# A change to a kernel

A Trainium2 kernel in raw Bass. Each change is traced through the code before it is run; then its result is given, and at the end why.

## The inputs

From the reference program:

~~~python
kernel_name = 'mk_seq_postln_d1_jaxref_r4_5794e5'
~~~

The reference program's inputs, by name, type and shape:

~~~text
L0_attn_x: float32 [16, 512, 256]
L0_attn_w_in: float32 [768, 256]
L0_attn_w_out: float32 [256, 256]
L0_ffn_wf: float32 [256, 256]
L0_ffn_uf: float32 [256, 256]
L0_ffn_bf: float32 [256]
L0_ffn_wi: float32 [256, 256]
L0_ffn_ui: float32 [256, 256]
L0_ffn_bi: float32 [256]
L0_ffn_wc: float32 [256, 256]
L0_ffn_uc: float32 [256, 256]
L0_ffn_bc: float32 [256]
L0_ffn_wo: float32 [256, 256]
L0_ffn_uo: float32 [256, 256]
L0_ffn_bo: float32 [256]
L0_ffn_in_c: float32 [256]
~~~

## The kernel

This version passes the check below. Parts that the changes do not touch are left out, as marked.

~~~python
import numpy as np
import concourse.bass as bass
from concourse import mybir
from contextlib import ExitStack
B, S, E = 16, 512, 256
H = 16
D = E // H
WIN = 128
NB = S // WIN
KC = E // 128
QUADS = H // 4
EPS = 1e-5
MASKED = -1e30
ROWS_Q = ((0, 0, 2), (2 * D, 0, 1))
ROWS_K = ((0, 0, 1), (D, 0, 2))
ROW_TILE = 3 * D
N_TILES = 8
ROW_BIAS = ROW_TILE + N_TILES
ROW_MAX = ROW_BIAS + 2
K_MAXIMA = ROW_MAX
K_SCORES = ROW_MAX + 1
PITCH = D + 1
VCOLS = H * PITCH + 16
STACK_DMAS = 8
MAXROW_DMAS = 2
def build(nc, x, xt, w_in, w_out, w_gates, u_gates, b_gates, w_o, u_o, b_o, in_c, pos_bias, tile_rows, out):
    F32, F32R, BF16 = mybir.dt.float32, mybir.dt.float32r, mybir.dt.bfloat16
    ACT, ALU, AX = mybir.ActivationFunctionType, mybir.AluOpType, mybir.AxisListType
    ctx = ExitStack()
    with ctx:
        def sb(name, shape, dt=F32):
            return ctx.enter_context(nc.sbuf_tensor(name, shape, dt))
        def sem(name):
            return ctx.enter_context(nc.semaphore(name))
        Win = sb("Win", [128, 2, KC, 3 * E], F32R)
        Wout = sb("Wout", [128, 2, KC, E], F32R)
        Wg = sb("Wg", [128, 2, KC, 3 * E], F32R)
        Ug = sb("Ug", [128, 2, KC, 3 * E], F32R)
        Wo = sb("Wo", [128, 2, KC, E], F32R)
        Uo = sb("Uo", [128, 2, KC, E], F32R)
        Qs = sb("Qs", [128, H // 2, S], F32R)
        Ks = sb("Ks", [128, H // 2, S], F32R)
        qk_parts = sb("qk_parts", [128, 2, 2, 2, S], F32R)
        Vp = sb("Vp", [128, NB, VCOLS])
        Pt = sb("Pt", [128, 4, 2 * S])
# ... lines 46 to 49 left out
        ctx_raw = sb("ctx_raw", [128, S])
# ... lines 51 to 53 left out
        x_res = sb("x_res", [128, NB, E])
        y = sb("y", [128, NB, E])
        stats = sb("stats", [128, NB, 6])
        mean_var = sb("mean_var", [128, NB, 2])
        var_eps = sb("var_eps", [128, NB])
        rstd = sb("rstd", [128, NB])
        x1T = sb("x1T", [128, 2, KC, S], F32R)
        gate = sb("gate", [128, 3, S])
        c2 = sb("c2", [128, KC, S])
        cT = sb("cT", [128, 2, KC, S], F32R)
        cu = sb("cu", [128, 2, NB, E], F32R)
        bias_raw = sb("bias_raw", [128, 3, KC])
        bias_half = sb("bias_half", [128, 2, KC])
        inc_sb = sb("inc_sb", [128, KC])
        bo_sb = sb("bo_sb", [128, E])
        minus_half = sb("minus_half", [128, NB])
        ident = sb("ident", [128, 128])
        ident_bf = sb("ident_bf", [128, 128], BF16)
        ident_r = sb("ident_r", [128, 128], F32R)
        mask = sb("mask", [128, 2, S], BF16)
        pos_raw = sb("pos_raw", [H, S])
        pos_parts = sb("pos_parts", [H, 2, S], F32R)
        tiles_raw = sb("tiles_raw", [N_TILES, 2, S])
        tiles_r = sb("tiles_r", [N_TILES, 2, S], F32R)
        banks = [ctx.enter_context(nc.psum_tensor(f"bank{i}", [128, S], F32)) for i in range(8)]
        MX, SC, CTX = banks[0:2], banks[2:4], banks[4]
        X, Y, Z = banks[5:8]
        x_hidden = gate[:, :, :]
        parts2 = (x1T, oT)
        ring = (x_res[:, :, :], y[:, :, :], o_tok[:, :, :],
                xt_raw[:, :, :].rearrange("p a b -> p (a b)").rearrange("p (n e) -> p n e", n=NB))
        x1_dram = nc.dram_tensor("x1_dram", [B, S, E], F32).ap()
        parts_dram = nc.dram_tensor("parts_dram", [2, 2, H // 2, 2, D, S], F32).ap()
        tok = "(n p) e -> p n e"
        weights_in, small_in, pos_in = sem("weights_in"), sem("small_in"), sem("pos_in")
        weights2_in = sem("weights2_in")
        xt_in, xres_in, x1_out, x1_in = sem("xt_in"), sem("xres_in"), sem("x1_out"), [sem(f"x1_in{i}") for i in range(4)]
        parts_out = [sem(f"parts_out{c}") for c in range(2)]
        stacked = [sem(f"stacked{c}") for c in range(2)]
        maxrow = [sem(f"maxrow{g}") for g in range(QUADS)]
        posrow = sem("posrow")
        out_sem = [sem("out0"), sem("out1")]
        const_ready, const_step, mem_ready, w_hi, w_lo, c_init = (
            sem("const_ready"), sem("const_step"), sem("mem_ready"), sem("w_hi"), sem("w_lo"), sem("c_init"))
        pos_split = sem("pos_split")
        waits_passed = sem("waits_passed")
        bias_ready = sem("bias_ready")
        mx_ready, sc_ready, mt_ready, pv_ready, ct_ready, v_ready, qk_ready, ot_ready, op_ready, xt_ready, f_ready = (
# ... lines 102 to 106 left out
        red_done, rden_done, o_done, qklo_done, otlo_done, y_done, stat_done, mv_done, x1_done = (
            sem(n) for n in ("red_done", "rden_done", "o_done", "qklo_done", "otlo_done", "y_done",
                             "stat_done", "mv_done", "x1_done"))
        x1lo_done, fc_done, c_done, clo_done, xlo_done = (
            sem(n) for n in ("x1lo_done", "fc_done", "c_done", "clo_done", "xlo_done"))
        masked_done, vareps_done, rstd_done = sem("masked_done"), sem("vareps_done"), sem("rstd_done")
        cu_ready, cu_sum, cuhi_done, culo_done = sem("cu_ready"), sem("cu_sum"), sem("cuhi_done"), sem("culo_done")
        t2_ready, t2hi, t2lo, o2_ready, h_done, z_done, st2, mv2, ve2, rs2, fin2 = (
            sem(n) for n in ("t2_ready", "t2hi", "t2lo", "o2_ready", "h_done", "z_done", "st2", "mv2", "ve2", "rs2", "fin2"))
        block = ctx.enter_context(nc.Block())
        own_wait = (nc.gpsimd.engine, nc.sync.engine)
        def real(t):
            return not isinstance(t, int) or 0 <= t < B
        def wait(eng, s, per, t, k):
            if isinstance(t, int):
                if t < 0:
                    return
                k, t = (per, B - 1) if t >= B else (k, t)
                if per * t + k <= 0:
                    return
            eng.wait_ge(s, per * t + k)
            if not isinstance(t, int) and eng.engine in own_wait:
                stand_alone(eng)
        def stand_alone(eng):
            eng.sem_inc(waits_passed, 1)
        def before(t, g):
            return (t, g - 1) if g else (t - 1, QUADS - 1)
# ... lines 134 to 139 left out
        def steps(eng, step, last=B):
            step(0, 0, 0)
            step(1, 0, 1)
            rounds = (last - 2) // 4
            with eng.Fori(0, rounds) as r:
                for i in range(4):
                    step(4 * r + (2 + i), r + (2 + i) // 4, (2 + i) % 4)
            for t in range(4 * rounds + 2, B):
                step(t, t // 4, t % 4)
        @block.sync
        def _(sp):
            v = "(c p) n -> p c n"
            w_stage = Pt[:, :, :].rearrange("p a b -> p (a b)")
            sp.dma_start(w_stage[:, 0:1536].rearrange("p (c n) -> p c n", c=KC), w_in.rearrange(v, p=128)).then_inc(weights_in, 16)
            sp.dma_start(xt_raw[:, :, :], xt[0].rearrange("(c p) s -> p c s", p=128)).then_inc(xt_in, 16)
            sp.dma_start(w_stage[:, 1536:2048].rearrange("p (c n) -> p c n", c=KC), w_out.rearrange(v, p=128)).then_inc(weights_in, 16)
            sp.dma_start(w_stage[:, 2048:3584].rearrange("p (c n) -> p c n", c=KC), w_gates.rearrange(v, p=128)).then_inc(weights_in, 16)
            sp.dma_start(w_stage[:, 3584:4096].rearrange("p (c n) -> p c n", c=KC), w_o.rearrange(v, p=128)).then_inc(weights_in, 16)
            sp.dma_start(gate[:, :, :].rearrange("p a b -> p (a b)").rearrange("p (c n) -> p c n", c=KC),
                         u_gates.rearrange(v, p=128)).then_inc(weights2_in, 16)
            sp.dma_start(ctx_raw[:, :].rearrange("p (c n) -> p c n", c=KC), u_o.rearrange(v, p=128)).then_inc(weights2_in, 16)
            sp.dma_start(pos_raw[:, :], pos_bias).then_inc(pos_in, 16)
            sp.dma_start(tiles_raw[:, :, :], tile_rows).then_inc(pos_in, 16)
            sp.dma_start(bias_raw[:, :, :], b_gates).then_inc(small_in, 16)
            sp.dma_start(inc_sb[:, :], in_c).then_inc(small_in, 16)
            sp.dma_start(bo_sb[:, :], b_o).then_inc(small_in, 16)
            sp.wait_ge(pos_split, 2)
            sp.wait_ge(mem_ready, 3)
            for par in range(2):
                for part in range(2):
                    r = 64 * par + ROW_BIAS + part
                    for b in range(H // 2):
                        h = 2 * b + par
                        sp.dma_start(Ks[r:r + 1, b, :].bitcast(F32), pos_parts[h:h + 1, part, :].bitcast(F32)).then_inc(posrow, 16)
            for par in range(2):
                for b in range(H // 2):
                    r = 64 * par + ROW_TILE
                    for which, dst in enumerate((Qs, Ks)):
                        sp.dma_start(dst[r:r + N_TILES, b, :].bitcast(F32), tiles_r[:, which, :].bitcast(F32)).then_inc(posrow, 16)
            def parts_to_dram(t, c):
                wait(sp, stacked[c], 16 * STACK_DMAS, t - 1, 16 * STACK_DMAS)
                for which in range(2):
                    wait(sp, qklo_done, 4, t, 2 * c + which + 1)
                    for part in range(2):
                        sp.dma_start(parts_dram[c, which, :, part, :, :],
                                     qk_parts[:, c, which, part, :].bitcast(F32)).then_inc(parts_out[c], 16)
            def stack(t, c):
                wait(sp, sc_ready, 32, t - 1, 16 * c + 16)
                wait(sp, parts_out[c], 64, t, 64)
                for which, (dst, groups) in enumerate(((Qs, ROWS_Q), (Ks, ROWS_K))):
                    src = parts_dram[c, which].rearrange("(b o) l d s -> o (l d) b s", o=2)
                    for odd in range(2):
                        for r, part, n in groups:
                            sp.dma_start(dst[64 * odd + r:64 * odd + r + n * D, 4 * c:4 * c + 4, :].bitcast(F32),
                                         src[odd, part * D:(part + n) * D, :, :]).then_inc(stacked[c], 16)
# ... lines 195 to 200 left out
            def iteration(t):
                if real(t + 1):
                    wait(sp, xlo_done, 1, t, 1)
                    sp.dma_start(xt_raw[:, :, :], xt[t + 1].rearrange("(c p) s -> p c s", p=128)).then_inc(xt_in, 16)
                if real(t - 1):
                    wait(sp, y_done, 2, t - 2, 2)
                    sp.dma_start(x_res[:, :, :], x[t - 1].rearrange(tok, p=128)).then_inc(xres_in, 16)
                if real(t):
                    max_to_stack(t, 0)
                    parts_to_dram(t, 1)
                    stack(t, 1)
                    max_to_stack(t, 1)
                if real(t - 1):
                    wait(sp, x1_done, 4, t - 1, 4)
                    sp.dma_start(x1_dram[t - 1].rearrange(tok, p=128), y[:, :, :]).then_inc(x1_out, 16)
                if real(t):
                    if real(t + 1):
                        parts_to_dram(t + 1, 0)
                    max_to_stack(t, 2)
                    if real(t + 1):
                        stack(t + 1, 0)
                    max_to_stack(t, 3)
            parts_to_dram(0, 0)
            stack(0, 0)
            iteration(0)
            iteration(1)
# ... lines 227 to 233 left out
            def load(t, i):
                sp.dma_start(ring[i], x1_dram[t].rearrange(tok, p=128)).then_inc(x1_in[i], 16)
            def move(t, rnd, i):
                if not isinstance(t, int) or t + 4 < B:
                    sp.wait_ge(z_done, t + 1)
                    stand_alone(sp)
                    load(t + 4, i)
                sp.wait_ge(fin2, 4 * t + 4)
                stand_alone(sp)
                sp.dma_start(out[t].rearrange(tok, p=128), Pt[:, i % 2, :].rearrange("p (n e) -> p n e", n=NB)).then_inc(out_sem[i % 2], 16)
            for i in range(4):
                load(i, i)
            steps(sp, move, B - 4)
            sp.wait_ge(out_sem[0], 16 * B // 2)
            sp.wait_ge(out_sem[1], 16 * B // 2)
        @block.gpsimd
        def _(pool):
            gp = nc.gpsimd
            gp.memset(ident[:, :], 0.0).then_inc(const_step, 1)
            gp.memset(mask[:, :, :], 0.0).then_inc(const_step, 1)
            gp.memset(minus_half[:, :], -0.5).then_inc(const_step, 1)
            pool.wait_ge(const_step, 3)
            gp.affine_select(out=ident[:, :], in_=ident[:, :], compare_op=ALU.not_equal, fill=1.0, base=0,
                             pattern=[[-1, 128]], channel_multiplier=1).then_inc(const_step, 1)
            m4 = mask[:, :, :].rearrange("p a (b c) -> p (a b) c", c=256)
            gp.affine_select(out=m4[:, :, 128:256], in_=m4[:, :, 128:256], compare_op=ALU.is_ge, fill=MASKED, base=0,
                             pattern=[[0, 4], [-1, 128]], channel_multiplier=1).then_inc(const_step, 1)
            gp.affine_select(out=m4[:, 1:4, 0:128], in_=m4[:, 1:4, 0:128], compare_op=ALU.is_ge, fill=MASKED, base=0,
                             pattern=[[0, 3], [1, 128]], channel_multiplier=-1).then_inc(const_step, 1)
            gp.memset(m4[:, 0, 0:128], MASKED).then_inc(const_step, 1)
            pool.wait_ge(const_step, 7)
            gp.tensor_copy(ident_bf[:, :], ident[:, :]).then_inc(const_ready, 1)
            gp.tensor_copy(ident_r[:, :], ident[:, :]).then_inc(const_ready, 1)
            def window(t, g, hh):
                p4 = Pt[:, hh, :].rearrange("p (j c) -> p j c", c=256)
                wait(pool, exp_done, 32, t, 8 * g + 2 * hh + 2)
                gp.affine_select(out=p4[:, :, 0:128], in_=p4[:, :, 0:128], compare_op=ALU.is_ge, fill=0.0, base=0,
                                 pattern=[[0, 4], [1, 128]], channel_multiplier=-1)
                gp.affine_select(out=p4[:, 0:3, 128:256], in_=p4[:, 0:3, 128:256], compare_op=ALU.is_ge, fill=0.0, base=0,
                                 pattern=[[0, 3], [-1, 128]], channel_multiplier=1).then_inc(masked_done, 1)
            def inverse_std(t):
                wait(pool, mv_done, 4, t, 4)
                gp.tensor_scalar(var_eps[:, :], mean_var[:, :, 1], EPS, None, ALU.add).then_inc(vareps_done, 1)
                wait(pool, vareps_done, 1, t, 1)
                wait(pool, x1_done, 4, t - 1, 4)
                gp.tensor_tensor(rstd[:, :], var_eps[:, :], minus_half[:, :], ALU.pow).then_inc(rstd_done, 1)
            def iteration(t):
                for g in range(QUADS):
                    pt, pg = before(t, g)
                    if real(pt):
                        for hh in range(4):
                            window(pt, pg, hh)
                    if g == 1 and real(t - 1):
                        inverse_std(t - 1)
            iteration(0)
            iteration(1)
            with pool.Fori(2, B - 1) as t:
                iteration(t)
            iteration(B - 1)
            iteration(B)
            def second(t):
                pool.wait_ge(mv2, 4 * t + 4)
                stand_alone(pool)
                gp.tensor_scalar(var_eps[:, :], mean_var[:, :, 1], EPS, None, ALU.add).then_inc(ve2, 1)
                pool.wait_ge(ve2, t + 1)
                stand_alone(pool)
                gp.tensor_tensor(rstd[:, :], var_eps[:, :], minus_half[:, :], ALU.pow).then_inc(rs2, 1)
            with pool.Fori(0, B) as t:
                second(t)
        @block.scalar
        def _(act):
            sc = nc.scalar
            w_stage = Pt[:, :, :].rearrange("p a b -> p (a b)")
            act.wait_ge(pos_in, 32)
            sc.activation(tiles_r[:, :, :], tiles_raw[:, :, :], ACT.Copy).then_inc(pos_split, 1)
            sc.activation(pos_parts[:, 0, :], pos_raw[:, :], ACT.Copy).then_inc(w_hi, 1)
            act.wait_ge(weights_in, 64)
            act.wait_ge(weights2_in, 32)
            for dst, src in ((Win, w_stage[:, 0:1536]), (Wout, w_stage[:, 1536:2048]), (Wg, w_stage[:, 2048:3584]),
                             (Wo, w_stage[:, 3584:4096]), (Ug, gate[:, :, :].rearrange("p a b -> p (a b)")),
                             (Uo, ctx_raw[:, :])):
                sc.activation(dst[:, 0, :, :].rearrange("p a b -> p (a b)"), src, ACT.Copy).then_inc(w_hi, 1)
            def x_hi(t):
                wait(act, xt_in, 16, t, 16)
                wait(act, v_ready, 2, t - 1, 2)
                sc.activation(xT[:, 0, :, :], xt_raw[:, :, :], ACT.Copy).then_inc(xhi_done, 1)
            def qk_hi(t, k, bank):
                if k % 2 == 0:
                    wait(act, parts_out[k // 2], 64, t - 1, 64)
                wait(act, qk_ready, 4, t, k + 1)
                sc.activation(qk_parts[:, k // 2, k % 2, 0, :], bank[:, :], ACT.Copy,
                              scale=float(D) ** -0.5 if k % 2 == 0 else 1.0).then_inc(qkhi_done, 1)
# ... lines 326 to 337 left out
            def max_row(t, g):
                pt, pg = before(t, g)
                wait(act, maxrow[pg], 16 * MAXROW_DMAS, pt, 16 * MAXROW_DMAS)
                wait(act, mt_ready, 4, t, g + 1)
                sc.activation(max_rows[:, :], CTX[0:16, 0:128], ACT.Copy, scale=-1.0).then_inc(maxrow_done, 1)
            def ctx_out(t, g):
                wait(act, pv_ready, 4, t, g + 1)
                wait(act, ct_ready, 4, t, g)
                sc.activation(ctx_raw[:, :], CTX[:, :], ACT.Copy).then_inc(ctx_done, 1)
# ... lines 347 to 356 left out
            def gates(t, k, bank):
                j, which = k // 3, k % 3
                wait(act, c_done, 2, t, j)
                wait(act, f_ready, 6, t, k + 1)
                if which < 2:
                    ins = sc.activation(gate[:, which, :], bank[:, :], ACT.Tanh, bias=bias_half[:, which, j:j + 1], scale=0.5)
                else:
                    ins = sc.activation(gate[:, which, :], bank[:, :], ACT.Tanh, bias=bias_raw[:, which, j:j + 1])
                ins.then_inc(gate_done, 1)
# ... lines 366 to 370 left out
            def iteration(t):
# ... lines 372 to 414 left out
                if p1: gates(t - 1, 2, Z)
                if now: exps(t, 2, 3)
                if now: max_row(t, 3)
                if p1: gates(t - 1, 3, X)
                if now: ctx_out(t, 2)
            act.wait_ge(bias_ready, 1)
            x_hi(0)
            act.wait_ge(c_init, 1)
            for j in range(KC):
                sc.activation(cT[:, 0, j, :], c2[:, j, :], ACT.Copy, scale=0.5).then_inc(w_hi, 1)
            act.wait_ge(w_lo, 7)
            qk_hi(0, 0, Y)
            qk_hi(0, 1, Z)
            iteration(0)
            iteration(1)
            with act.Fori(2, B - 1) as t:
                iteration(t)
# ... lines 432 to 443 left out
            def hidden(t, rnd, i):
                if not isinstance(t, int) or t + 1 < B:
                    hi2(t + 1, (i + 1) % 2)
                if not isinstance(t, int) or t >= 2:
                    act.wait_ge(z_done, t - 1)
                for a in range(2):
                    act.wait_ge(o2_ready, 2 * t + (a + 1))
                    sc.activation(Pt[:, 2 + i % 2, S * a:S * a + S], banks[4 + 2 * (i % 2) + a][:, :], ACT.Tanh).then_inc(h_done, 1)
            hi2(0, 0)
            steps(act, hidden)
        @block.vector
        def _(dve):
            ve = nc.vector
            def minus_hi(out_, in_, hi, scale=1.0):
                return ve.scalar_tensor_tensor(out_, in_, scale, hi.bitcast(F32), op0=ALU.mult, op1=ALU.subtract)
            w_stage = Pt[:, :, :].rearrange("p a b -> p (a b)")
            ve.memset(Qs[:, :, :].bitcast(F32), 1.0).then_inc(mem_ready, 1)
            ve.memset(Ks[:, :, :].bitcast(F32), 1.0).then_inc(mem_ready, 1)
            ve.memset(Vp[:, :, :], 1.0).then_inc(mem_ready, 1)
            ve.memset(c2[:, :, :], 2.0).then_inc(mem_ready, 1)
            dve.wait_ge(w_hi, 1)
            minus_hi(pos_parts[:, 1, :], pos_raw[:, :], pos_parts[:, 0, :]).then_inc(pos_split, 1)
            dve.wait_ge(small_in, 48)
            ve.tensor_scalar(bias_half[:, :, :], bias_raw[:, 0:2, :], 0.5, None, ALU.mult).then_inc(bias_ready, 1)
            dve.wait_ge(mem_ready, 4)
            for j in range(KC):
                ins = ve.tensor_scalar(c2[:, j, :], c2[:, j, :], inc_sb[:, j:j + 1], None, ALU.mult)
            ins.then_inc(c_init, 1)
            for n, (dst, src) in enumerate(((Win, w_stage[:, 0:1536]), (Wout, w_stage[:, 1536:2048]), (Wg, w_stage[:, 2048:3584]),
                                            (Wo, w_stage[:, 3584:4096]), (Ug, gate[:, :, :].rearrange("p a b -> p (a b)")),
                                            (Uo, ctx_raw[:, :]))):
                dve.wait_ge(w_hi, n + 2)
                minus_hi(dst[:, 1, :, :].rearrange("p a b -> p (a b)"), src,
                         dst[:, 0, :, :].rearrange("p a b -> p (a b)")).then_inc(w_lo, 1)
            def x_lo(t):
                wait(dve, xhi_done, 1, t, 1)
                minus_hi(xT[:, 1, :, :], xt_raw[:, :, :], xT[:, 0, :, :]).then_inc(xlo_done, 1)
            def qk_lo(t, k, bank):
                wait(dve, qkhi_done, 4, t, k + 1)
                minus_hi(qk_parts[:, k // 2, k % 2, 1, :], bank[:, :], qk_parts[:, k // 2, k % 2, 0, :],
                         float(D) ** -0.5 if k % 2 == 0 else 1.0).then_inc(qklo_done, 1)
            def maxima(t, g, hh):
                if hh == 0:
                    wait(dve, mt_ready, 4, t, g)
                for a in range(2):
                    wait(dve, mx_ready, 32, t, 8 * g + 2 * hh + a + 1)
                    at = 8 * (hh % 2) + 4 * (hh // 2) + 2 * a
                    ve.tensor_reduce(out=max_q[:, at:at + 2],
                                     in_=MX[a][:, :].rearrange("p (n k) -> p n k", n=2), axis=AX.X, op=ALU.max).then_inc(red_done, 1)
# ... lines 493 to 513 left out
            def statistics(t):
                for n in range(NB):
                    wait(dve, y_done, 2, t, n // 2 + 1)
                    ve.bn_stats(stats[:, n, :], y[:, n, :]).then_inc(stat_done, 1)
                for n in range(NB):
                    wait(dve, stat_done, 4, t, n + 1)
                    stand_alone(dve)
                    ve.bn_aggr(mean_var[:, n, :], stats[:, n, :]).then_inc(mv_done, 1)
            def layernorm(t):
                wait(dve, rstd_done, 1, t, 1)
                for n in range(NB):
                    ve.tensor_scalar(y[:, n, :], y[:, n, :], mean_var[:, n, 0:1], rstd[:, n:n + 1],
                                     ALU.subtract, ALU.mult).then_inc(x1_done, 1)
            def x1_lo(t, c, bank):
                wait(dve, x1hi_done, 2, t, c + 1)
                minus_hi(x1T[:, 1, c, :], bank[:, :], x1T[:, 0, c, :]).then_inc(x1lo_done, 1)
            def update(t, j):
                wait(dve, gate_done, 6, t, 3 * j + 3)
                if j == 0:
# ... lines 533 to 541 left out
            def iteration(t):
# ... lines 543 to 582 left out
                    normalise(t, 1, X)
                    maxima(t, 3, 1)
                    maxima(t, 3, 2)
                if p1: update(t - 1, 0)
                if now:
                    maxima(t, 3, 3)
            x_lo(0)
            for j in range(KC):
                dve.wait_ge(w_hi, 8 + j)
                minus_hi(cT[:, 1, j, :], c2[:, j, :], cT[:, 0, j, :], 0.5).then_inc(w_lo, 1)
            qk_lo(0, 0, Y)
            qk_lo(0, 1, Z)
            iteration(0)
            iteration(1)
            with dve.Fori(2, B - 1) as t:
                iteration(t)
# ... lines 599 to 609 left out
            def lo2(t, i):
                for c in range(KC):
                    dve.wait_ge(t2hi, 2 * t + (c + 1))
                    minus_hi(parts2[i][:, 1, c, :], banks[2 * i + c][:, :], parts2[i][:, 0, c, :]).then_inc(t2lo, 1)
            def finish(t, rnd, i):
                if not isinstance(t, int) or t + 1 < B:
                    lo2(t + 1, (i + 1) % 2)
                if not isinstance(t, int) or t >= 2:
                    dve.wait_ge(out_sem[i % 2], 16 * 2 * rnd + (16 if i >= 2 else 0))
                z = Pt[:, i % 2, :].rearrange("p (n e) -> p n e", n=NB)
                dve.wait_ge(h_done, 2 * t + 2)
                ve.tensor_tensor(z, Pt[:, 2 + i % 2, :].rearrange("p (n e) -> p n e", n=NB), ring[i], ALU.add).then_inc(z_done, 1)
                dve.wait_ge(z_done, t + 1)
                for n in range(NB):
                    ve.bn_stats(stats[:, n, :], z[:, n, :]).then_inc(st2, 1)
                for n in range(NB):
                    dve.wait_ge(st2, 4 * t + (n + 1))
                    stand_alone(dve)
                    ve.bn_aggr(mean_var[:, n, :], stats[:, n, :]).then_inc(mv2, 1)
                dve.wait_ge(rs2, t + 1)
                for n in range(NB):
                    ve.tensor_scalar(z[:, n, :], z[:, n, :], mean_var[:, n, 0:1], rstd[:, n:n + 1],
                                     ALU.subtract, ALU.mult).then_inc(fin2, 1)
            lo2(0, 0)
            steps(dve, finish)
        @block.tensor
        def _(pe):
            te = nc.tensor
            PASSES = ((0, 0), (0, 1), (1, 0))
# ... lines 639 to 644 left out
            def masked_scores(t, g, hh):
# ... lines 646 to 649 left out
                for a in range(2):
                    wait(pe, red_done, 32, t, 8 * g + 2 * hh + a - 1)
                    for n in (2 * a, 2 * a + 1):
                        lo = max(n - 1, 0) * WIN
                        width = (n + 1) * WIN - lo
                        end = 256 * (n % 2) + 256
                        te.matmul(MX[a][:, end - width:end], q[:, n * WIN:(n + 1) * WIN], k[:, lo:(n + 1) * WIN],
                                  start=(n % 2 == 0), stop=False, skip_group_check=True)
                    ins = te.matmul(MX[a][:, :], ident_bf[:, :], mask[:, a, :], start=False, stop=True, skip_group_check=True)
                    ins.then_inc(mx_ready, 1)
            def max_transpose(t, g):
                wait(pe, red_done, 32, t, 8 * g + 8)
                wait(pe, ctx_done, 4, t, g - 1)
                te.transpose(CTX[0:16, 0:128], max_q[:, :], ident[:, :]).then_inc(mt_ready, 1)
            def scores(t, g, hh):
                base, blk = head(g, hh)
# ... lines 666 to 697 left out
            def project_qk(t, k, bank):
                wait(pe, xlo_done, 1, t, 1)
                col = E * (k % 2) + 128 * (k // 2)
                product(bank[:, :], [(lambda a, c=c: Win[:, a, c, col:col + 128], lambda b, c=c: xT[:, b, c, :])
                                     for c in range(KC)], qk_ready)
# ... lines 703 to 732 left out
            def iteration(t):
# ... lines 734 to 833 left out
                if now:
                    values(t, 2, t)
            pe.wait_ge(const_ready, 2)
            pe.wait_ge(w_lo, 8)
            pe.wait_ge(posrow, 16 * 4 * H)
            project_qk(0, 0, Y)
            project_qk(0, 1, Z)
            iteration(0)
            iteration(1)
            with pe.Fori(2, B - 1) as t:
                iteration(t)
            iteration(B - 1)
# ... lines 846 to 882 left out
def kernel(L0_attn_x, L0_attn_w_in, L0_attn_w_out, L0_ffn_wf, L0_ffn_uf, L0_ffn_bf, L0_ffn_wi, L0_ffn_ui, L0_ffn_bi,
# ... lines 884 to 886 left out
    def rows(a):
        return np.ascontiguousarray(a)
    slopes = np.exp2(-(np.arange(H, dtype=np.float32) + 1.0) * 8.0 / H).astype(np.float32)
    positions = np.arange(S, dtype=np.float32) - S // 2
# ... lines 891 to 895 left out
    arrays = {
# ... lines 897 to 904 left out
        "u_o": rows(np.transpose(L0_ffn_uo)),
        "b_o": rows(np.broadcast_to(np.reshape(L0_ffn_bo, (1, E)), (128, E))),
        "in_c": rows(np.transpose(np.reshape(L0_ffn_in_c, (KC, 128)))),
        "pos_bias": -slopes[:, None] * positions[None, :],
        "tile_rows": tile_rows,
    }
    nc = bacc.Bacc("TRN2", target_bir_lowering=False, num_devices=1)
    args = [nc.dram_tensor(f"in_{n}", a.shape, mybir.dt.from_np(a.dtype), kind="ExternalInput").ap() for n, a in arrays.items()]
    result = nc.dram_tensor("result", (B, S, E), mybir.dt.float32, kind="ExternalOutput").ap()
# ... lines 914 to 917 left out
~~~

## The check

Each version is built for the chip and then run in the instruction-level simulator with its race detector on. The run must end, and the outputs must be finite and agree with the reference within bounds. A version can fail by a data race, a semaphore race, a deadlock, NaN or inf, wrong values, a read of memory that it has not written, or a refusal by the build. The simulator fills memory that was never written with NaN and refuses most reads of bytes that still belong to an earlier tile.

## Change 1, to the kernel above

~~~diff
--- before.py
+++ after.py
@@ -54,9 +54,9 @@
         x_res = sb("x_res", [128, NB, E])
         y = sb("y", [128, NB, E])
         stats = sb("stats", [128, NB, 6])
-        mean_var = sb("mean_var", [128, NB, 2])
+        mean_var = sb("mean_var", [128, 2, NB, 2])
         var_eps = sb("var_eps", [128, NB])
-        rstd = sb("rstd", [128, NB])
+        rstd = sb("rstd", [128, 2, NB])
         x1T = sb("x1T", [128, 2, KC, S], F32R)
         gate = sb("gate", [128, 3, S])
         c2 = sb("c2", [128, KC, S])
@@ -70,7 +70,7 @@
         ident = sb("ident", [128, 128])
         ident_bf = sb("ident_bf", [128, 128], BF16)
         ident_r = sb("ident_r", [128, 128], F32R)
-        mask = sb("mask", [128, 2, S], BF16)
+        mask = sb("mask", [128, 2, 2, 32], BF16)
         pos_raw = sb("pos_raw", [H, S])
         pos_parts = sb("pos_parts", [H, 2, S], F32R)
         tiles_raw = sb("tiles_raw", [N_TILES, 2, S])
@@ -82,20 +82,21 @@
         parts2 = (x1T, oT)
         ring = (x_res[:, :, :], y[:, :, :], o_tok[:, :, :],
                 xt_raw[:, :, :].rearrange("p a b -> p (a b)").rearrange("p (n e) -> p n e", n=NB))
+        z_ring = [Pt[:, i, :].rearrange("p (n e) -> p n e", n=NB) for i in range(4)]
+        h_ring = [c2[:, :, :], gate[:, 0:2, :]]
         x1_dram = nc.dram_tensor("x1_dram", [B, S, E], F32).ap()
         parts_dram = nc.dram_tensor("parts_dram", [2, 2, H // 2, 2, D, S], F32).ap()
         tok = "(n p) e -> p n e"
-        weights_in, small_in, pos_in = sem("weights_in"), sem("small_in"), sem("pos_in")
-        weights2_in = sem("weights2_in")
+        win_in, weights_in, small_in, pos_in = sem("win_in"), sem("weights_in"), sem("small_in"), sem("pos_in")
         xt_in, xres_in, x1_out, x1_in = sem("xt_in"), sem("xres_in"), sem("x1_out"), [sem(f"x1_in{i}") for i in range(4)]
         parts_out = [sem(f"parts_out{c}") for c in range(2)]
         stacked = [sem(f"stacked{c}") for c in range(2)]
         maxrow = [sem(f"maxrow{g}") for g in range(QUADS)]
         posrow = sem("posrow")
-        out_sem = [sem("out0"), sem("out1")]
-        const_ready, const_step, mem_ready, w_hi, w_lo, c_init = (
-            sem("const_ready"), sem("const_step"), sem("mem_ready"), sem("w_hi"), sem("w_lo"), sem("c_init"))
-        pos_split = sem("pos_split")
+        out_sem = [sem(f"out{i}") for i in range(4)]
+        const_ready, const_step, mem_ready, v_ones, w_hi, w_lo, c_init = (
+            sem(n) for n in ("const_ready", "const_step", "mem_ready", "v_ones", "w_hi", "w_lo", "c_init"))
+        pos_split, pos_hi, c0_hi, c0_lo = sem("pos_split"), sem("pos_hi"), sem("c0_hi"), sem("c0_lo")
         waits_passed = sem("waits_passed")
         bias_ready = sem("bias_ready")
         mx_ready, sc_ready, mt_ready, pv_ready, ct_ready, v_ready, qk_ready, ot_ready, op_ready, xt_ready, f_ready = (
@@ -114,6 +115,9 @@
         t2_ready, t2hi, t2lo, o2_ready, h_done, z_done, st2, mv2, ve2, rs2, fin2 = (
             sem(n) for n in ("t2_ready", "t2hi", "t2lo", "o2_ready", "h_done", "z_done", "st2", "mv2", "ve2", "rs2", "fin2"))
         block = ctx.enter_context(nc.Block())
+        w_stage = Pt[:, :, :].rearrange("p a b -> p (a b)")
+        STAGED = ((Win, w_stage[:, 0:1536]), (Wout, w_stage[:, 1536:2048]), (Wg, w_stage[:, 2048:3584]),
+                  (Wo, w_stage[:, 3584:4096]), (Ug, gate[:, :, :].rearrange("p a b -> p (a b)")), (Uo, ctx_raw[:, :]))
         own_wait = (nc.gpsimd.engine, nc.sync.engine)
         def real(t):
             return not isinstance(t, int) or 0 <= t < B
@@ -149,33 +153,30 @@
         @block.sync
         def _(sp):
             v = "(c p) n -> p c n"
-            w_stage = Pt[:, :, :].rearrange("p a b -> p (a b)")
-            sp.dma_start(w_stage[:, 0:1536].rearrange("p (c n) -> p c n", c=KC), w_in.rearrange(v, p=128)).then_inc(weights_in, 16)
             sp.dma_start(xt_raw[:, :, :], xt[0].rearrange("(c p) s -> p c s", p=128)).then_inc(xt_in, 16)
-            sp.dma_start(w_stage[:, 1536:2048].rearrange("p (c n) -> p c n", c=KC), w_out.rearrange(v, p=128)).then_inc(weights_in, 16)
-            sp.dma_start(w_stage[:, 2048:3584].rearrange("p (c n) -> p c n", c=KC), w_gates.rearrange(v, p=128)).then_inc(weights_in, 16)
-            sp.dma_start(w_stage[:, 3584:4096].rearrange("p (c n) -> p c n", c=KC), w_o.rearrange(v, p=128)).then_inc(weights_in, 16)
-            sp.dma_start(gate[:, :, :].rearrange("p a b -> p (a b)").rearrange("p (c n) -> p c n", c=KC),
-                         u_gates.rearrange(v, p=128)).then_inc(weights2_in, 16)
-            sp.dma_start(ctx_raw[:, :].rearrange("p (c n) -> p c n", c=KC), u_o.rearrange(v, p=128)).then_inc(weights2_in, 16)
+            sp.dma_start(w_stage[:, 0:1536].rearrange("p (c n) -> p c n", c=KC), w_in.rearrange(v, p=128)).then_inc(win_in, 16)
             sp.dma_start(pos_raw[:, :], pos_bias).then_inc(pos_in, 16)
             sp.dma_start(tiles_raw[:, :, :], tile_rows).then_inc(pos_in, 16)
             sp.dma_start(bias_raw[:, :, :], b_gates).then_inc(small_in, 16)
             sp.dma_start(inc_sb[:, :], in_c).then_inc(small_in, 16)
             sp.dma_start(bo_sb[:, :], b_o).then_inc(small_in, 16)
-            sp.wait_ge(pos_split, 2)
-            sp.wait_ge(mem_ready, 3)
-            for par in range(2):
-                for part in range(2):
-                    r = 64 * par + ROW_BIAS + part
-                    for b in range(H // 2):
-                        h = 2 * b + par
-                        sp.dma_start(Ks[r:r + 1, b, :].bitcast(F32), pos_parts[h:h + 1, part, :].bitcast(F32)).then_inc(posrow, 16)
-            for par in range(2):
-                for b in range(H // 2):
+            sp.dma_start(w_stage[:, 1536:2048].rearrange("p (c n) -> p c n", c=KC), w_out.rearrange(v, p=128)).then_inc(weights_in, 16)
+            sp.dma_start(w_stage[:, 2048:3584].rearrange("p (c n) -> p c n", c=KC), w_gates.rearrange(v, p=128)).then_inc(weights_in, 16)
+            sp.dma_start(w_stage[:, 3584:4096].rearrange("p (c n) -> p c n", c=KC), w_o.rearrange(v, p=128)).then_inc(weights_in, 16)
+            sp.dma_start(gate[:, :, :].rearrange("p a b -> p (a b)").rearrange("p (c n) -> p c n", c=KC),
+                         u_gates.rearrange(v, p=128)).then_inc(weights_in, 16)
+            sp.dma_start(ctx_raw[:, :].rearrange("p (c n) -> p c n", c=KC), u_o.rearrange(v, p=128)).then_inc(weights_in, 16)
+            def constant_rows():
+                sp.wait_ge(pos_split, 2)
+                for par in range(2):
                     r = 64 * par + ROW_TILE
                     for which, dst in enumerate((Qs, Ks)):
-                        sp.dma_start(dst[r:r + N_TILES, b, :].bitcast(F32), tiles_r[:, which, :].bitcast(F32)).then_inc(posrow, 16)
+                        sp.dma_start(dst[r:r + N_TILES, :, :].bitcast(F32),
+                                     tiles_r[:, which, :].bitcast(F32).unsqueeze(1).to_broadcast([N_TILES, H // 2, S])).then_inc(posrow, 16)
+                    for part in range(2):
+                        r = 64 * par + ROW_BIAS + part
+                        sp.dma_start(Ks[r:r + 1, :, :].bitcast(F32),
+                                     pos_parts[H // 2 * par:H // 2 * (par + 1), part, :].bitcast(F32)).then_inc(posrow, 16)
             def parts_to_dram(t, c):
                 wait(sp, stacked[c], 16 * STACK_DMAS, t - 1, 16 * STACK_DMAS)
                 for which in range(2):
@@ -220,6 +221,8 @@
                     if real(t + 1):
                         stack(t + 1, 0)
                     max_to_stack(t, 3)
+            sp.wait_ge(mem_ready, 2)
+            constant_rows()
             parts_to_dram(0, 0)
             stack(0, 0)
             iteration(0)
@@ -240,30 +243,33 @@
                     load(t + 4, i)
                 sp.wait_ge(fin2, 4 * t + 4)
                 stand_alone(sp)
-                sp.dma_start(out[t].rearrange(tok, p=128), Pt[:, i % 2, :].rearrange("p (n e) -> p n e", n=NB)).then_inc(out_sem[i % 2], 16)
+                sp.dma_start(out[t].rearrange(tok, p=128), z_ring[i]).then_inc(out_sem[i], 16)
             for i in range(4):
                 load(i, i)
             steps(sp, move, B - 4)
-            sp.wait_ge(out_sem[0], 16 * B // 2)
-            sp.wait_ge(out_sem[1], 16 * B // 2)
+            for i in range(4):
+                sp.wait_ge(out_sem[i], 16 * B // 4)
         @block.gpsimd
         def _(pool):
             gp = nc.gpsimd
+            gp.memset(Qs[:, :, :].bitcast(F32), 1.0).then_inc(mem_ready, 1)
             gp.memset(ident[:, :], 0.0).then_inc(const_step, 1)
-            gp.memset(mask[:, :, :], 0.0).then_inc(const_step, 1)
+            gp.memset(mask[:, :, :, :], 0.0).then_inc(const_step, 1)
             gp.memset(minus_half[:, :], -0.5).then_inc(const_step, 1)
             pool.wait_ge(const_step, 3)
             gp.affine_select(out=ident[:, :], in_=ident[:, :], compare_op=ALU.not_equal, fill=1.0, base=0,
                              pattern=[[-1, 128]], channel_multiplier=1).then_inc(const_step, 1)
-            m4 = mask[:, :, :].rearrange("p a (b c) -> p (a b) c", c=256)
-            gp.affine_select(out=m4[:, :, 128:256], in_=m4[:, :, 128:256], compare_op=ALU.is_ge, fill=MASKED, base=0,
-                             pattern=[[0, 4], [-1, 128]], channel_multiplier=1).then_inc(const_step, 1)
-            gp.affine_select(out=m4[:, 1:4, 0:128], in_=m4[:, 1:4, 0:128], compare_op=ALU.is_ge, fill=MASKED, base=0,
-                             pattern=[[0, 3], [1, 128]], channel_multiplier=-1).then_inc(const_step, 1)
-            gp.memset(m4[:, 0, 0:128], MASKED).then_inc(const_step, 1)
-            pool.wait_ge(const_step, 7)
+            gp.memset(mask[:, 0, 0, :], MASKED).then_inc(const_step, 1)
+            for m in range(4):
+                own, prev = mask[32 * m:32 * m + 32, :, 1, :], mask[32 * m:32 * m + 32, 1, 0, :]
+                gp.affine_select(out=own, in_=own, compare_op=ALU.is_ge, fill=MASKED, base=0,
+                                 pattern=[[0, 2], [-1, 32]], channel_multiplier=1).then_inc(const_step, 1)
+                gp.affine_select(out=prev, in_=prev, compare_op=ALU.is_ge, fill=MASKED, base=0,
+                                 pattern=[[1, 32]], channel_multiplier=-1).then_inc(const_step, 1)
+            pool.wait_ge(const_step, 13)
             gp.tensor_copy(ident_bf[:, :], ident[:, :]).then_inc(const_ready, 1)
             gp.tensor_copy(ident_r[:, :], ident[:, :]).then_inc(const_ready, 1)
+            gp.memset(Vp[:, :, :], 1.0).then_inc(v_ones, 1)
             def window(t, g, hh):
                 p4 = Pt[:, hh, :].rearrange("p (j c) -> p j c", c=256)
                 wait(pool, exp_done, 32, t, 8 * g + 2 * hh + 2)
@@ -273,10 +279,10 @@
                                  pattern=[[0, 3], [-1, 128]], channel_multiplier=1).then_inc(masked_done, 1)
             def inverse_std(t):
                 wait(pool, mv_done, 4, t, 4)
-                gp.tensor_scalar(var_eps[:, :], mean_var[:, :, 1], EPS, None, ALU.add).then_inc(vareps_done, 1)
+                gp.tensor_scalar(var_eps[:, :], mean_var[:, 0, :, 1], EPS, None, ALU.add).then_inc(vareps_done, 1)
                 wait(pool, vareps_done, 1, t, 1)
                 wait(pool, x1_done, 4, t - 1, 4)
-                gp.tensor_tensor(rstd[:, :], var_eps[:, :], minus_half[:, :], ALU.pow).then_inc(rstd_done, 1)
+                gp.tensor_tensor(rstd[:, 0, :], var_eps[:, :], minus_half[:, :], ALU.pow).then_inc(rstd_done, 1)
             def iteration(t):
                 for g in range(QUADS):
                     pt, pg = before(t, g)
@@ -291,27 +297,19 @@
                 iteration(t)
             iteration(B - 1)
             iteration(B)
-            def second(t):
+            def second(t, rnd, i):
                 pool.wait_ge(mv2, 4 * t + 4)
                 stand_alone(pool)
-                gp.tensor_scalar(var_eps[:, :], mean_var[:, :, 1], EPS, None, ALU.add).then_inc(ve2, 1)
+                gp.tensor_scalar(var_eps[:, :], mean_var[:, i % 2, :, 1], EPS, None, ALU.add).then_inc(ve2, 1)
                 pool.wait_ge(ve2, t + 1)
                 stand_alone(pool)
-                gp.tensor_tensor(rstd[:, :], var_eps[:, :], minus_half[:, :], ALU.pow).then_inc(rs2, 1)
-            with pool.Fori(0, B) as t:
-                second(t)
+                gp.tensor_tensor(rstd[:, i % 2, :], var_eps[:, :], minus_half[:, :], ALU.pow).then_inc(rs2, 1)
+            steps(pool, second)
         @block.scalar
         def _(act):
             sc = nc.scalar
-            w_stage = Pt[:, :, :].rearrange("p a b -> p (a b)")
-            act.wait_ge(pos_in, 32)
-            sc.activation(tiles_r[:, :, :], tiles_raw[:, :, :], ACT.Copy).then_inc(pos_split, 1)
-            sc.activation(pos_parts[:, 0, :], pos_raw[:, :], ACT.Copy).then_inc(w_hi, 1)
-            act.wait_ge(weights_in, 64)
-            act.wait_ge(weights2_in, 32)
-            for dst, src in ((Win, w_stage[:, 0:1536]), (Wout, w_stage[:, 1536:2048]), (Wg, w_stage[:, 2048:3584]),
-                             (Wo, w_stage[:, 3584:4096]), (Ug, gate[:, :, :].rearrange("p a b -> p (a b)")),
-                             (Uo, ctx_raw[:, :])):
+            def weights_hi(n):
+                dst, src = STAGED[n]
                 sc.activation(dst[:, 0, :, :].rearrange("p a b -> p (a b)"), src, ACT.Copy).then_inc(w_hi, 1)
             def x_hi(t):
                 wait(act, xt_in, 16, t, 16)
@@ -415,16 +413,25 @@
                 if p1: gates(t - 1, 2, Z)
                 if now: exps(t, 2, 3)
                 if now: max_row(t, 3)
+                if now: ctx_out(t, 2)
                 if p1: gates(t - 1, 3, X)
-                if now: ctx_out(t, 2)
-            act.wait_ge(bias_ready, 1)
             x_hi(0)
-            act.wait_ge(c_init, 1)
-            for j in range(KC):
-                sc.activation(cT[:, 0, j, :], c2[:, j, :], ACT.Copy, scale=0.5).then_inc(w_hi, 1)
-            act.wait_ge(w_lo, 7)
+            act.wait_ge(win_in, 16)
+            weights_hi(0)
+            act.wait_ge(pos_in, 32)
+            sc.activation(tiles_r[:, :, :], tiles_raw[:, :, :], ACT.Copy).then_inc(pos_split, 1)
+            sc.activation(pos_parts[:, 0, :], pos_raw[:, :], ACT.Copy).then_inc(pos_hi, 1)
             qk_hi(0, 0, Y)
             qk_hi(0, 1, Z)
+            act.wait_ge(weights_in, 80)
+            for n in range(1, 6):
+                weights_hi(n)
+            act.wait_ge(bias_ready, 1)
+            act.wait_ge(c_init, 2)
+            for j in range(KC):
+                sc.activation(cT[:, 0, j, :], c2[:, j, :], ACT.Copy, scale=0.5).then_inc(c0_hi, 1)
+            act.wait_ge(v_ones, 1)
+            act.wait_ge(w_lo, 6)
             iteration(0)
             iteration(1)
             with act.Fori(2, B - 1) as t:
@@ -448,7 +455,7 @@
                     act.wait_ge(z_done, t - 1)
                 for a in range(2):
                     act.wait_ge(o2_ready, 2 * t + (a + 1))
-                    sc.activation(Pt[:, 2 + i % 2, S * a:S * a + S], banks[4 + 2 * (i % 2) + a][:, :], ACT.Tanh).then_inc(h_done, 1)
+                    sc.activation(h_ring[i % 2][:, a, :], banks[4 + 2 * (i % 2) + a][:, :], ACT.Tanh).then_inc(h_done, 1)
             hi2(0, 0)
             steps(act, hidden)
         @block.vector
@@ -456,23 +463,9 @@
             ve = nc.vector
             def minus_hi(out_, in_, hi, scale=1.0):
                 return ve.scalar_tensor_tensor(out_, in_, scale, hi.bitcast(F32), op0=ALU.mult, op1=ALU.subtract)
-            w_stage = Pt[:, :, :].rearrange("p a b -> p (a b)")
-            ve.memset(Qs[:, :, :].bitcast(F32), 1.0).then_inc(mem_ready, 1)
-            ve.memset(Ks[:, :, :].bitcast(F32), 1.0).then_inc(mem_ready, 1)
-            ve.memset(Vp[:, :, :], 1.0).then_inc(mem_ready, 1)
-            ve.memset(c2[:, :, :], 2.0).then_inc(mem_ready, 1)
-            dve.wait_ge(w_hi, 1)
-            minus_hi(pos_parts[:, 1, :], pos_raw[:, :], pos_parts[:, 0, :]).then_inc(pos_split, 1)
-            dve.wait_ge(small_in, 48)
-            ve.tensor_scalar(bias_half[:, :, :], bias_raw[:, 0:2, :], 0.5, None, ALU.mult).then_inc(bias_ready, 1)
-            dve.wait_ge(mem_ready, 4)
-            for j in range(KC):
-                ins = ve.tensor_scalar(c2[:, j, :], c2[:, j, :], inc_sb[:, j:j + 1], None, ALU.mult)
-            ins.then_inc(c_init, 1)
-            for n, (dst, src) in enumerate(((Win, w_stage[:, 0:1536]), (Wout, w_stage[:, 1536:2048]), (Wg, w_stage[:, 2048:3584]),
-                                            (Wo, w_stage[:, 3584:4096]), (Ug, gate[:, :, :].rearrange("p a b -> p (a b)")),
-                                            (Uo, ctx_raw[:, :]))):
-                dve.wait_ge(w_hi, n + 2)
+            def weights_lo(n):
+                dst, src = STAGED[n]
+                dve.wait_ge(w_hi, n + 1)
                 minus_hi(dst[:, 1, :, :].rearrange("p a b -> p (a b)"), src,
                          dst[:, 0, :, :].rearrange("p a b -> p (a b)")).then_inc(w_lo, 1)
             def x_lo(t):
@@ -518,11 +511,11 @@
                 for n in range(NB):
                     wait(dve, stat_done, 4, t, n + 1)
                     stand_alone(dve)
-                    ve.bn_aggr(mean_var[:, n, :], stats[:, n, :]).then_inc(mv_done, 1)
+                    ve.bn_aggr(mean_var[:, 0, n, :], stats[:, n, :]).then_inc(mv_done, 1)
             def layernorm(t):
                 wait(dve, rstd_done, 1, t, 1)
                 for n in range(NB):
-                    ve.tensor_scalar(y[:, n, :], y[:, n, :], mean_var[:, n, 0:1], rstd[:, n:n + 1],
+                    ve.tensor_scalar(y[:, n, :], y[:, n, :], mean_var[:, 0, n, 0:1], rstd[:, 0, n:n + 1],
                                      ALU.subtract, ALU.mult).then_inc(x1_done, 1)
             def x1_lo(t, c, bank):
                 wait(dve, x1hi_done, 2, t, c + 1)
@@ -583,15 +576,28 @@
                     normalise(t, 1, X)
                     maxima(t, 3, 1)
                     maxima(t, 3, 2)
+                if now:
+                    maxima(t, 3, 3)
                 if p1: update(t - 1, 0)
-                if now:
-                    maxima(t, 3, 3)
+            ve.memset(c2[:, :, :], 2.0).then_inc(c_init, 1)
+            ve.memset(Ks[:, :, :].bitcast(F32), 1.0).then_inc(mem_ready, 1)
             x_lo(0)
-            for j in range(KC):
-                dve.wait_ge(w_hi, 8 + j)
-                minus_hi(cT[:, 1, j, :], c2[:, j, :], cT[:, 0, j, :], 0.5).then_inc(w_lo, 1)
+            weights_lo(0)
+            dve.wait_ge(pos_hi, 1)
+            minus_hi(pos_parts[:, 1, :], pos_raw[:, :], pos_parts[:, 0, :]).then_inc(pos_split, 1)
             qk_lo(0, 0, Y)
             qk_lo(0, 1, Z)
+            dve.wait_ge(small_in, 48)
+            ve.tensor_scalar(bias_half[:, :, :], bias_raw[:, 0:2, :], 0.5, None, ALU.mult).then_inc(bias_ready, 1)
+            dve.wait_ge(c_init, 1)
+            for j in range(KC):
+                ins = ve.tensor_scalar(c2[:, j, :], c2[:, j, :], inc_sb[:, j:j + 1], None, ALU.mult)
+            ins.then_inc(c_init, 1)
+            for n in range(1, 6):
+                weights_lo(n)
+            for j in range(KC):
+                dve.wait_ge(c0_hi, j + 1)
+                minus_hi(cT[:, 1, j, :], c2[:, j, :], cT[:, 0, j, :], 0.5).then_inc(c0_lo, 1)
             iteration(0)
             iteration(1)
             with dve.Fori(2, B - 1) as t:
@@ -614,24 +620,28 @@
             def finish(t, rnd, i):
                 if not isinstance(t, int) or t + 1 < B:
                     lo2(t + 1, (i + 1) % 2)
-                if not isinstance(t, int) or t >= 2:
-                    dve.wait_ge(out_sem[i % 2], 16 * 2 * rnd + (16 if i >= 2 else 0))
-                z = Pt[:, i % 2, :].rearrange("p (n e) -> p n e", n=NB)
+                if not isinstance(t, int) or t >= 4:
+                    dve.wait_ge(out_sem[i], 16 * rnd)
                 dve.wait_ge(h_done, 2 * t + 2)
-                ve.tensor_tensor(z, Pt[:, 2 + i % 2, :].rearrange("p (n e) -> p n e", n=NB), ring[i], ALU.add).then_inc(z_done, 1)
+                ve.tensor_tensor(z_ring[i], h_ring[i % 2].rearrange("p a (n e) -> p (a n) e", e=E), ring[i], ALU.add).then_inc(z_done, 1)
+                if not isinstance(t, int) or t >= 1:
+                    layernorm2(t - 1, i - 1)
                 dve.wait_ge(z_done, t + 1)
                 for n in range(NB):
-                    ve.bn_stats(stats[:, n, :], z[:, n, :]).then_inc(st2, 1)
+                    ve.bn_stats(stats[:, n, :], z_ring[i][:, n, :]).then_inc(st2, 1)
                 for n in range(NB):
                     dve.wait_ge(st2, 4 * t + (n + 1))
                     stand_alone(dve)
-                    ve.bn_aggr(mean_var[:, n, :], stats[:, n, :]).then_inc(mv2, 1)
+                    ve.bn_aggr(mean_var[:, i % 2, n, :], stats[:, n, :]).then_inc(mv2, 1)
+            def layernorm2(t, i):
                 dve.wait_ge(rs2, t + 1)
+                z = z_ring[i % 4]
                 for n in range(NB):
-                    ve.tensor_scalar(z[:, n, :], z[:, n, :], mean_var[:, n, 0:1], rstd[:, n:n + 1],
+                    ve.tensor_scalar(z[:, n, :], z[:, n, :], mean_var[:, i % 2, n, 0:1], rstd[:, i % 2, n:n + 1],
                                      ALU.subtract, ALU.mult).then_inc(fin2, 1)
             lo2(0, 0)
             steps(dve, finish)
+            layernorm2(B - 1, B - 1)
         @block.tensor
         def _(pe):
             te = nc.tensor
@@ -650,12 +660,14 @@
                 for a in range(2):
                     wait(pe, red_done, 32, t, 8 * g + 2 * hh + a - 1)
                     for n in (2 * a, 2 * a + 1):
-                        lo = max(n - 1, 0) * WIN
-                        width = (n + 1) * WIN - lo
-                        end = 256 * (n % 2) + 256
-                        te.matmul(MX[a][:, end - width:end], q[:, n * WIN:(n + 1) * WIN], k[:, lo:(n + 1) * WIN],
+                        keys = k[:, (n - 1) * WIN:(n + 1) * WIN] if n else k[:, 0:WIN].unsqueeze(1).to_broadcast([K_MAXIMA, 2, WIN])
+                        te.matmul(MX[a][:, 256 * (n % 2):256 * (n % 2) + 256], q[:, n * WIN:(n + 1) * WIN], keys,
                                   start=(n % 2 == 0), stop=False, skip_group_check=True)
-                    ins = te.matmul(MX[a][:, :], ident_bf[:, :], mask[:, a, :], start=False, stop=True, skip_group_check=True)
+                    for m in range(4):
+                        cut = MX[a][32 * m:32 * m + 32, :].rearrange("p (n c) -> p n c", n=4)[:, :, 32 * m:32 * m + 32]
+                        edge = mask[:, :, :, :].rearrange("p n b c -> p (n b) c") if a == 0 else \
+                            mask[:, 1, :, :].unsqueeze(1).to_broadcast([128, 2, 2, 32])
+                        ins = te.matmul(cut, ident_bf[:, 32 * m:32 * m + 32], edge, start=False, stop=True, skip_group_check=True)
                     ins.then_inc(mx_ready, 1)
             def max_transpose(t, g):
                 wait(pe, red_done, 32, t, 8 * g + 8)
@@ -834,11 +846,13 @@
                 if now:
                     values(t, 2, t)
             pe.wait_ge(const_ready, 2)
-            pe.wait_ge(w_lo, 8)
-            pe.wait_ge(posrow, 16 * 4 * H)
+            pe.wait_ge(w_lo, 1)
             project_qk(0, 0, Y)
             project_qk(0, 1, Z)
+            pe.wait_ge(posrow, 16 * 8)
             iteration(0)
+            pe.wait_ge(w_lo, 6)
+            pe.wait_ge(c0_lo, 2)
             iteration(1)
             with pe.Fori(2, B - 1) as t:
                 iteration(t)
@@ -905,7 +919,7 @@
         "u_o": rows(np.transpose(L0_ffn_uo)),
         "b_o": rows(np.broadcast_to(np.reshape(L0_ffn_bo, (1, E)), (128, E))),
         "in_c": rows(np.transpose(np.reshape(L0_ffn_in_c, (KC, 128)))),
-        "pos_bias": -slopes[:, None] * positions[None, :],
+        "pos_bias": -np.concatenate([slopes[0::2], slopes[1::2]])[:, None] * positions[None, :],
         "tile_rows": tile_rows,
     }
     nc = bacc.Bacc("TRN2", target_bir_lowering=False, num_devices=1)
~~~

### Trace

1. Hunks in order.
- Shapes: `mean_var` and `rstd` gain a slot axis of 2; `mask` shrinks to `[128, 2, 2, 32]`.
- New views: `z_ring` (four slots of `Pt`), `h_ring` (`c2`, `gate[:, 0:2, :]`), `STAGED`. New semaphores: `win_in`, `v_ones`, `pos_hi`, `c0_hi`, `c0_lo`, four `out_sem`.
- SP: loads reordered, `constant_rows` with 8 DMAs, stores from `z_ring[i]`.
- Pool: memsets of `Qs` and `Vp`, new `mask` build, slotted statistics, `steps(pool, second)`.
- ACT: new prologue, `ctx_out(t, 2)` before `gates(t - 1, 3, X)`, tanh into `h_ring`.
- DVE: new prologue, `maxima(t, 3, 3)` before `update(t - 1, 0)`, `layernorm2` one step late.
- PE: broadcast keys for n = 0, four mask matmuls per `MX` bank, new prologue waits.
- Host: rows of `pos_bias` permuted.

2. Prologue counts. `weights_in`: five DMAs give 80, and ACT waits for 80. `win_in`: one DMA, waited at 16. `mem_ready`: Pool (`Qs`) plus DVE (`Ks`) give 2, and SP waits for 2. `pos_split`: one from ACT, one from DVE, waited at 2. `c_init`: the memset gives 1, DVE waits for 1, the second multiply gives 2, ACT waits for 2. `w_hi` and `w_lo` each reach 6, with `weights_lo(n)` waiting `n + 1`. `posrow`: 2 × (2 + 2) = 8 DMAs give 128 = `16 * 8`. `const_step`: 3 + 1 + 1 + 8 = 13. Every multi-source wait is at its full total.

3. Can the prologue cycle? ACT runs `x_hi(0)`, `weights_hi(0)` and the pos copies, then waits for `qk_ready`. PE needs `const_ready` from Pool, and `w_lo >= 1` and `xlo_done`, which DVE produces before `qk_lo`. ACT's later `bias_ready` and `c_init >= 2` come from DVE lines ahead of `weights_lo(1..5)`. DVE waits for `c0_hi` only after `w_lo` reached 6, and ACT raises `c0_hi` before its own `w_lo >= 6`. The chain runs through.

4. Staging reuse. `Pt`, `gate` and `ctx_raw` hold weights until `weights_lo(5)`. ACT overwrites them only inside `iteration(0)` or later, behind `act.wait_ge(w_lo, 6)`. PE enters `iteration(0)` with only `Win` split, and waits `w_lo >= 6` and `c0_lo >= 2` before `iteration(1)`. The printed `t - 1` work is guarded by `p1`. PE's `iteration` and `v_out` are left out, so a use of `Wout` at t = 0, or a `Vp` writer other than ACT, is not visible. ACT waits `v_ones` before its loop.

5. `constant_rows`. Row `8 * par + b` of the permuted `pos_bias` is head `2b + par`, the head the old loop placed in block b of half `par`. Source `[8, 512]` and destination `[1, 8, 512]` both hold 4096 elements, each with partitions in dim 0. The tile-row source repeats along a free dim. The Trainium skill, "DMA: Bandwidth & Descriptors", allows a repeating source and forbids only a repeating destination. Rows 48–55 and 56–57 (plus 64) are disjoint from the stacked rows 0–47 and from max row 58. Both memsets precede these DMAs through `mem_ready`.

6. `mask` writes. After `const_step >= 3`: the memset on `[:, 0, 0, :]`, `own` on `[.., :, 1, :]`, `prev` on `[.., 1, 0, :]`. These are disjoint and start at partitions 0, 32, 64, 96. PE reads behind `const_ready >= 2`, raised after the wait for 13. `base=0` assumes a channel index counted from the slice start; the Trainium skill does not say. The mask feeds only the row maximum.

7. Mask matmuls. For a = 0, n = 0 writes columns 0:256 with `start=True`, and n = 1 writes 256:512 with the bits clear, so it overwrites. All 512 columns are then set on all four quadrants, and the four `start=False` matmuls accumulate. `cut` is `[32, 4, 32]`, the diagonal block of each 128-column group. `edge` for a = 0 is all-masked, own, prev, own, which matches the duplicated keys, block 0, block 0 as previous, and block 1. For a = 1 it is prev, own, prev, own. `ident_bf[:, 32m:32m + 32]` selects mask rows 32m onward. Free sizes are 128 on both sides, and 256 for `keys`.

8. Is output at partition 96 legal? The Trainium skill, "TensorE: Matmul & The Clock Gate", puts the column tile at the output's start partition, among 0/32/64/96, and reports a 4×4 packing. The same page carries a remark on an unsupported quadrant 3 in the XBUS table, which leaves some risk at m = 3. It also states that matmuls finish in program order, so one `mx_ready` increment on m = 3 covers all six. All four use the same 128 rows, so among these four no two row tiles share the bank.

9. Off-diagonal blocks are no longer masked here. They rest on `tile_rows`, whose construction is left out. With 32-key tiles, the distances −3..−1 and 5..7 coincide modulo `N_TILES = 8` and stay apart from the valid 0..4, which fits. A maximum that is moderately too high cancels in the normalisation.

10. Reorders in the main loop. `gates(t - 1, 3)` waits `c_done` from `update(t - 1, 0)`, which waits `gate_done` from `gates(t - 1, 2)`, earlier on ACT. `update` now follows `maxima(t, 3, 3)`, which needs only `mx_ready`. `ctx_out(t, 2)` needs `values(t, 2, t)`, last in PE's iteration. No printed line makes either wait on `gates(t - 1, 3)`; the rest of PE's order is left out.

11. Second phase, slots. t = 0, 1 skip the `out_sem` wait. t = 2, 3 wait for 0. t = 4 (rnd 1, slot 0) waits 16, the store of t = 0. t = 15 (rnd 3, slot 3) waits 48, the store of t = 11. Each slot ends at 64 = `16 * B // 4`. The next store on a slot needs a later `fin2`, so one DMA is in flight per semaphore. `hidden(t)` waits `z_done >= t - 1`, the add of t − 2 that read the same `h_ring` slot. The last readers of `c2` and `gate` and the waits of `output` behind `o2_ready` are left out.

12. Statistics. `layernorm2(t - 1, i - 1)` at i = 0 gives slot 3 and parity 1, right for t − 1 = 3; the final call (15, 15) gives the same pair. `finish(t + 1)` passes `rs2 >= t + 1` inside `layernorm2(t)` before `bn_stats` and `bn_aggr`. That orders the rewrite of `stats`, and Pool's rewrite of `var_eps` after its `pow`. `rstd[:, i % 2]` is rewritten behind `mv2 >= 4t + 4`, raised after `layernorm2(t - 2)` and intervening DVE waits. The read of z follows the `z_done` wait of the previous step.

13. Can the late `fin2` block SP? `move(t)` waits on `finish(t + 1)`, which needs the load of t + 2, issued in `move(t - 2)`, and the store of t − 3. Both come earlier. `fin2` reaches 64 through the final call.

14. Weighing. No printed line gives a certain fault. The possible ones, in the order met, are a refusal of the m = 3 matmul or of the broadcast operands, then an ordering gap in left-out lines (`Wout` at t = 0, first `h_ring` writes). The riskiest new printed access is PE's early start beside staged weights, closed by `pe.wait_ge(w_lo, 6)` and `act.wait_ge(w_lo, 6)`. The forecast is a pass.

Verdict before the run: it passes the check (chance of passing: 60 in 100).

### Result

The version failed with a data race.

~~~text
RaceCondition: Serialization hazard (Pool instruction with Q7 core 2 reading SBUF partitions 32-47 then Pool instruction with Q7 core 0 reading SBUF partitions 32-47): the earlier instruction is Pool instruction #10 and engine Pool is only synchronized with Pool instructions through #8 when the current instruction issues; two Q7 cores both reading, or both writing, the same 16 SBUF partitions at the same time can corrupt data and hang the Pool engine (seen on trn2 hardware). Make the Pool engine wait for the earlier instruction's completion before it issues the current one.
Earlier instruction:
I-511 :  PL TensorScalarAffineSelect out=[dt.float32@ident_set:[[128, 128], [1, 128]]] in=[R[Pool_val_1065353216_512], dt.float32@ident_set:[[128, 128], [1, 128]]] base=0 pattern=[[-1, 128]] channel_multiplier=1 compare_op=AluOpType.not_equal fill_value=nan  update:S[const_step]++1
Current instruction:
I-521 :  PL TensorScalarAffineSelect out=[dt.bfloat16@mask_set+4128:[[128, 32], [64, 2], [1, 32]]] in=[R[Pool_val_-246811958_522], dt.bfloat16@mask_set+4128:[[128, 32], [64, 2], [1, 32]]] base=0 pattern=[[0, 2], [-1, 32]] channel_multiplier=1 compare_op=AluOpType.is_ge fill_value=nan  update:S[const_step]++1
~~~

## Trying a fix

The message names Pool #10, the `affine_select` on `ident`, as the earlier instruction, and the `own` select at mask partition 32 as the current one; Pool is synchronized only through #8. A Pool operand's Q7 cores count from its start partition: `ident` starts at 0, so core 2 reads partitions 32-47; `own` at m = 1 starts at 32, so core 0 reads them. The change's `32 * m` slices set this off. The last wait, `pool.wait_ge(const_step, 3)`, covers only the three memsets. The fifth increment, the full-width memset of `mask[:, 0, 0, :]`, has the same slip for writes. A repair must complete both before m = 1; one wait for 3 + 1 + 1 = 5 before the loop does. The eight selects use cores 0 and 1 on disjoint partitions, or the same core on the same ones. The wait for 13 covers the copies.

~~~diff
--- before.py
+++ after.py
@@ -261,4 +261,5 @@
                              pattern=[[-1, 128]], channel_multiplier=1).then_inc(const_step, 1)
             gp.memset(mask[:, 0, 0, :], MASKED).then_inc(const_step, 1)
+            pool.wait_ge(const_step, 5)
             for m in range(4):
                 own, prev = mask[32 * m:32 * m + 32, :, 1, :], mask[32 * m:32 * m + 32, 1, 0, :]
~~~

Before the loop exactly five increments of `const_step` have been issued, so the wait can be met, and the eight later ones are ordered after it. Both full-width instructions are then complete before any slice starts at 32, 64 or 96. The total stays 13 and no storage is added. The other printed Pool operands start at partition 0. What remains is a second fault behind this early one, likely in left-out PE lines or at the `h_ring` handover; a pass is more likely than not. Chance of passing: 77 in 100.

The patched version passed the check.

The run confirms that one wait for 5 cures the fault; no run was made on a chip. "covers only the three memsets" is false: the earlier memset of `Qs` is complete behind that wait too. It does not count in `const_step`. The patch keeps the whole change, giving up only a possible overlap of the two selects at m = 0 with the full-width instructions. By the rule the same wait could stand just before m = 1, since each Q7 core takes its instructions in order; no run tried it there.

## Why change 1 failed

The deciding rule comes from the message: two Q7 cores must not both read, or both write, the same 16 partitions unsynchronised, even in different tensors. The Trainium skill, "GPSIMD Engine Reference", adds that consecutive Pool instructions are no barrier between cores. Before the change the selects were just as unordered, but all started at partition 0 and spanned 128, so each partition stayed with one core. The message reports corruption and hangs on trn2.

The trace in hindsight. Step 6 stopped short at a sentence that is true as far as it goes: "These are disjoint and start at partitions 0, 32, 64, 96." It checked byte overlap within `mask` and never set the new selects beside their Pool neighbour, the select on `ident`.

The printed code showed ten Pool instructions between `pool.wait_ge(const_step, 3)` and `pool.wait_ge(const_step, 13)` with no wait. Six of them are the only printed Pool instructions that start off partition 0. That, with the skill's warning that Q7 cores run ahead of each other, marked the place, though the rule about two reads came with the message.

The counts in steps 2, 5 and 11 hold on recount. Step 14's "No printed line gives a certain fault" was false. So was its claim that the riskiest new printed access is "PE's early start beside staged weights": the unordered Pool selects were missing from its list of possible faults, and the forecast of a pass rested on that list. Its suspects (the m = 3 matmul, the broadcast operands, `Wout`, `h_ring`) stand unchanged in the patched version.

To carry over. When Pool compute instructions have operands that start at different partitions, count the cores from each operand's start. Where two instructions both read, or both write, the same 16 partitions with different cores, check for a completion wait between them. Disjoint bytes or different tensors do not close the check.
